# A change to a kernel

A Trainium2 kernel in Tile for eight cores. Each change is traced through the code before it is run; then its result is given, and at the end why.

## The inputs

From the reference program:

~~~python
kernel_name = 'mk_seq_postln_d1_jaxref_r8_1cb8d7'
~~~

The reference program's inputs, by name, type and shape, before any split over the cores:

~~~text
L0_attn_hidden_states: bfloat16 [4, 256, 256]
L0_attn_ln_w: bfloat16 [256]
L0_attn_ln_b: bfloat16 [256]
L0_attn_W_in: bfloat16 [256, 1288]
L0_attn_dt_bias: bfloat16 [8]
L0_attn_A_log: bfloat16 [8]
L0_attn_D: bfloat16 [8]
L0_attn_norm_w: bfloat16 [512]
L0_attn_W_out: bfloat16 [512, 256]
L0_attn_fc1_w: bfloat16 [256, 1024]
L0_attn_fc1_b: bfloat16 [1024]
L0_attn_fc2_w: bfloat16 [1024, 256]
L0_attn_fc2_b: bfloat16 [256]
L0_ffn_w_fc: bfloat16 [640, 256]
L0_ffn_w_proj: bfloat16 [256, 640]
~~~

## The kernel

This version passes the check below.

~~~python
import contextlib
import concourse.bass as bass
import concourse.tile as tile
from concourse import mybir
AF = mybir.ActivationFunctionType
OP = mybir.AluOpType
BF = mybir.dt.bfloat16
F32 = mybir.dt.float32
PSUM = bass.MemoryType.PSUM
EPS = 1e-5
def input_shard_spec():
    every = ("core_a", "core_b", "hbm")
    return {
        "L0_attn_hidden_states": (("core_a", "core_b"), None, None),
        "L0_ffn_w_fc": (every, None),
        "L0_ffn_w_proj": (every, None),
    }
def kernel(tc, ins, outs):
    nc = tc.nc
    x_in = ins["L0_attn_hidden_states"].ap()
    out = outs[0]
    V, S, G, T, Y = nc.vector, nc.scalar, nc.gpsimd, nc.tensor, nc.sync
    with contextlib.ExitStack() as st:
        sb = st.enter_context(tc.sbuf_pool(name="sb", bufs=1))
        ps = st.enter_context(tc.tile_pool(name="ps", bufs=1, space=PSUM))
        st.enter_context(tc.manual_schedule())
        def sbt(shape, dt, name):
            return sb.tile(shape, dt, name=name)
        def bank(n, name, dt=F32):
            return ps.tile([128, 512 if dt == F32 else 1024], dt, name=name, tag=f"b{n}")
        def mm(o, l, r, start=False, stop=False):
            T.matmul(o, l, r, start=start, stop=stop, skip_group_check=True)
        x2 = sbt([128, 2, 256], BF, "x2")
        W = sbt([128, 2, 776], BF, "W")
        Wz = sbt([128, 2, 512], BF, "Wz")
        F1 = sbt([128, 2, 1024], BF, "F1")
        Wo = sbt([128, 4, 256], BF, "Wo")
        F2 = sbt([128, 8, 256], BF, "F2")
        wfs = sbt([80, 256], BF, "wfs")
        wps = sbt([32, 640], BF, "wps")
        rows = sbt([128, 16], BF, "rows")
        lw = sbt([128, 128], BF, "lw")
        rowb = sbt([128, 8], BF, "rowb")
        lwb = sbt([128, 128], BF, "lwb")
        lwc = sbt([128, 128], BF, "lwc")
        rowd = sbt([128, 256], BF, "rowd")
        w_in = ins["L0_attn_W_in"].ap().rearrange("(c p) n -> p c n", p=128)
        asum = sbt([128, 2], F32, "asum")
        asums = sbt([128, 8, 2], F32, "asums")
        qloc = sbt([128, 320], BF, "qloc")
        qf = sbt([128, 2, 8, 80], BF, "qf")
        qp = sbt([128, 8, 160], BF, "qp")
        every = sbt([128, 8, 256], BF, "every")
        V.memset(lw[:], 0.0)
        V.memset(rows[:], 0.0)
        V.memset(lwb[:], 0.0)
        V.memset(rowb[:], 0.0)
        V.memset(lwc[:], 0.0)
        V.memset(rowd[:], 0.0)
        Y.dma_start(out=x2[:], in_=x_in[0].rearrange("(h p) f -> p h f", p=128))
        S.dma_start(out=lw[0:2, :], in_=ins["L0_attn_ln_w"].ap().rearrange("(k p) -> k p", p=128))
        S.dma_start(out=lw[2:4, :], in_=ins["L0_attn_ln_b"].ap().rearrange("(k p) -> k p", p=128))
        S.preload_act_table_set("natural_log_exp_and_others")
        Y.dma_start(out=wfs[:], in_=ins["L0_ffn_w_fc"].ap())
        Y.dma_start(out=wps[:], in_=ins["L0_ffn_w_proj"].ap())
        Y.dma_start(out=W[:], in_=w_in[:, :, 512:1288])
        Y.dma_start(out=Wz[:], in_=w_in[:, :, 0:512])
        Y.dma_start(out=F1[:], in_=ins["L0_attn_fc1_w"].ap().rearrange("(c p) n -> p c n", p=128))
        Y.dma_start(out=Wo[:], in_=ins["L0_attn_W_out"].ap().rearrange("(c p) n -> p c n", p=128))
        Y.dma_start(out=F2[:], in_=ins["L0_attn_fc2_w"].ap().rearrange("(c p) n -> p c n", p=128))
        onesb = sbt([128, 128], BF, "onesb")
        G.memset(onesb[:], 1.0)
        ident = sbt([128, 128], BF, "ident")
        G.affine_select(ident[:], onesb[:], pattern=[[-1, 128]], compare_op=OP.is_equal, fill=0.0,
                        base=0, channel_multiplier=1)
        G.dma_start(out=rows[0:1, 0:8], in_=ins["L0_attn_A_log"].ap().unsqueeze(0))
        G.dma_start(out=rows[0:1, 8:16], in_=ins["L0_attn_dt_bias"].ap().unsqueeze(0))
        tri = sbt([128, 128], BF, "tri")
        G.affine_select(tri[:], onesb[:], pattern=[[1, 128]], compare_op=OP.is_ge, fill=0.0,
                        base=0, channel_multiplier=-1)
        G.dma_start(out=rowb[0:1, 0:8], in_=ins["L0_attn_D"].ap().unsqueeze(0))
        G.dma_start(out=rowd[0:1, :], in_=ins["L0_attn_fc2_b"].ap().unsqueeze(0))
        G.dma_start(out=lwc[0:8, :], in_=ins["L0_attn_fc1_b"].ap().rearrange("(k p) -> k p", p=128))
        G.dma_start(out=lwb[0:4, :], in_=ins["L0_attn_norm_w"].ap().rearrange("(c p) -> c p", p=128))
        half_g = G.partition_id() % 2
        cc = st.enter_context(tc.collective(replica_groups=[list(range(8))], sems=7,
                                            shared_outs=[asums[:], qf[:], qp[:], every[:]]))
        xown = sbt([128, 256], BF, "xown")
        G.tensor_copy(xown[:], x2[:, bass.ds(half_g, 1), :].rearrange("p a f -> p (a f)"))
        epst = sbt([128, 1], F32, "epst")
        V.memset(epst[:], EPS)
        tab = sbt([128, 2], F32, "tab")
        V.memset(tab[:, 0:1], 0.0)
        V.memset(tab[:, 1:2], 1.0)
        mhalf = sbt([128, 1], F32, "mhalf")
        V.memset(mhalf[:], -0.5)
        onesf = sbt([128, 128], F32, "onesf")
        V.memset(onesf[:], 1.0)
        half_v = V.partition_id() % 2
        ident2 = sbt([128, 128], BF, "ident2")
        V.tensor_scalar(ident2[:], ident[:], 2.0, None, op0=OP.mult)
        maskn = sbt([128, 128], BF, "maskn")
        V.tensor_scalar(maskn[:], tri[:], 1.0, 30000.0, op0=OP.subtract, op1=OP.mult)
        stri = sbt([128, 128], BF, "stri")
        V.tensor_tensor(stri[:], onesb[:], tri[:], op=OP.subtract)
        sel0 = ident[:, 0:1].to_broadcast([128, 128])
        mask4 = maskn[:].unsqueeze(1).to_broadcast([128, 4, 128])
        sm = bank(0, "sm")
        seg = [bank(1 + g, f"seg{g}") for g in range(2)]
        pt = [bank(4, "ptp", BF), bank(3, "pto", BF)]
        wt = bank(5, "wt", BF)
        wb = bank(7, "wb")
        pm = bank(6, "pm")
        pA = pm[:, 256:264]
        def warm(n, b):
            for _ in range(n):
                mm(b[:], ident[:], onesb[:].unsqueeze(1).to_broadcast([128, 4, 128]), start=True, stop=True)
        warm(5, wb)
        mm(pA, sel0, rows[:, 0:8], start=True, stop=True)
        for g in range(2):
            mm(seg[g][:], ident[:], mask4, start=True)
        for c in range(2):
            T.transpose(wt[:, c * 80:(c + 1) * 80], wfs[:, c * 128:(c + 1) * 128], ident[0:80, 0:80])
        mm(sm[:, 112:116], lw[:], ident[:, 0:4], start=True, stop=True)
        for c in range(5):
            T.transpose(wt[:, 160 + c * 32:192 + c * 32], wps[:, c * 128:(c + 1) * 128], ident[0:32, 0:32])
        st6 = sbt([128, 2, 6], F32, "st6")
        mv1 = sbt([128, 2, 2], F32, "mv1")
        for t in range(2):
            V.bn_stats(st6[:, t, :], x2[:, t, :])
        for t in range(2):
            V.bn_aggr(mv1[:, t, :], st6[:, t, :])
        rs1 = sbt([128, 2], F32, "rs1")
        Aneg = sbt([128, 8], F32, "Aneg")
        S.activation(rs1[:], mv1[:, :, 1], AF.Ln, bias=epst[:])
        S.activation(rs1[:], rs1[:], AF.Exp, scale=-0.5)
        S.activation(Aneg[:], pA, AF.Exp)
        S.preload_act_table_set("softplus")
        wT = sbt([128, 320], BF, "wT")
        xn = sbt([128, 2, 256], BF, "xn")
        for t in range(2):
            V.tensor_scalar(xn[:, t, :], x2[:, t, :], mv1[:, t, 0:1], rs1[:, t:t + 1], op0=OP.subtract, op1=OP.mult)
        lnf = sbt([128, 4], F32, "lnf")
        V.tensor_copy(lnf[:], sm[:, 112:116])
        V.tensor_copy(wT[:], wt[:, 0:320])
        pd = bank(5, "pd")
        for t in range(2):
            for c in range(2):
                T.transpose(pt[1][:, (t * 2 + c) * 128:(t * 2 + c + 1) * 128], xn[:, t, c * 128:(c + 1) * 128], ident[:])
        for c in range(2):
            T.transpose(pt[0][:, c * 128:(c + 1) * 128], xn[:, 0, c * 128:(c + 1) * 128], ident[:])
        mm(pd[:, 0:16], sel0, rows[:, 8:16].unsqueeze(1).to_broadcast([128, 2, 8]), start=True)
        warm(2, wb)
        hso = sbt([128, 2, 128], BF, "hso")
        hsp = sbt([128, 2, 128], BF, "hsp")
        for c in range(2):
            V.tensor_scalar(hso[:, c, :], pt[1][:, bass.ds(half_v * 256 + c * 128, 128)], lnf[:, c:c + 1], lnf[:, 2 + c:3 + c],
                            op0=OP.mult, op1=OP.add)
            S.activation(hsp[:, c, :], pt[0][:, c * 128:(c + 1) * 128], AF.Identity,
                         bias=lnf[:, 2 + c:3 + c], scale=lnf[:, c:c + 1])
        V.tensor_scalar(Aneg[:], Aneg[:], -1.0, None, op0=OP.mult)
        halfm = sbt([128, 1], F32, "halfm")
        V.tensor_copy(halfm[:], tab[:, bass.ds(half_v, 1)])
        V.tensor_reduce(asum[:], wT[:].rearrange("p (w n) -> p w n", w=2), mybir.AxisListType.X, OP.add,
                        apply_absolute_value=True)
        Wc = sbt([128, 2, 4, 2, 64], BF, "Wc")
        for c in range(2):
            G.tensor_copy(Wc[:, c].rearrange("p k g n -> p g k n"),
                          W[:, c, 256:768].rearrange("p (g k n) -> p g k n", g=2, k=4))
        pxb = bank(4, "pxb")
        for t in (0, 1):
            for c in range(2):
                mm(pd[:, t * 8:t * 8 + 8], (hso, hsp)[t][:, c, :], W[:, c, 768:776], stop=(t == 1 and c == 1))
                if t == 1 and c == 0:
                    mm(pm[:, 0:256], ident2[:], xown[:], start=True)
        for c in range(2):
            mm(pxb[:, 256:384], hso[:, c, :], W[:, c, 0:128], start=(c == 0))
        for c in range(2):
            mm(pxb[:, 384:512], W[:, c, 128:256], hso[:, c, :])
        for c in range(2):
            mm(pxb[:, 0:256], hsp[:, c, :], W[:, c, 0:256], stop=(c == 1))
        mm(sm[:, 96:98], onesf[:], asum[:], start=True, stop=True)
        pc = bank(7, "pc")
        for k in range(4):
            for c in range(2):
                mm(pc[:, k * 128:(k + 1) * 128], Wc[:, c, k].rearrange("p g n -> p (g n)"), hso[:, c, :],
                   start=(k == 0 and c == 0), stop=(k == 3 and c == 1))
        dt = sbt([128, 16], F32, "dt")
        S.activation(dt[:], pd[:, 0:16], AF.Softplus)
        S.preload_act_table_set("exp_and_others")
        dtA = sbt([128, 2, 8], BF, "dtA")
        V.tensor_tensor(dtA[:], dt[:].rearrange("p (t h) -> p t h", t=2),
                        Aneg[:].unsqueeze(1).to_broadcast([128, 2, 8]), op=OP.mult)
        mm(sm[:, 48:56], sel0, rowb[:], start=True, stop=True)
        dtAn = sbt([128, 8], BF, "dtAn")
        V.tensor_scalar(dtAn[:], dtA[:, 0, :], -1.0, None, op0=OP.mult)
        mm(sm[:, 72:80], stri[:], dtA[:, 1, :], start=True, stop=True)
        xbs = sbt([128, 512], BF, "xbs")
        V.tensor_copy(xbs[:, 256:512], pxb[:, 256:512])
        ew = sbt([128, 8], F32, "ew")
        Db = sbt([128, 8], F32, "Db")
        xo = xbs[:, 256:384].rearrange("p (g q) -> p g q", g=2)
        xp = xbs[:, 0:128].rearrange("p (g q) -> p g q", g=2)
        CT = sbt([128, 4, 128], BF, "CT")
        V.tensor_copy(CT[:], pc[:].rearrange("p (k i) -> p k i", k=4))
        V.tensor_copy(xbs[:, 0:256], pxb[:, 0:256])
        S.activation(ew[:], sm[:, 72:80], AF.Exp)
        wp = sbt([128, 8], F32, "wp")
        V.scalar_tensor_tensor(wp[:], dt[:, 8:16], halfm[:], ew[:], op0=OP.mult, op1=OP.mult)
        asl = sbt([128, 2], F32, "asl")
        V.tensor_copy(asl[:], sm[:, 96:98])
        for g in range(2):
            for k in range(4):
                h = g * 4 + k
                mm(seg[g][:, k * 128:(k + 1) * 128], dtA[:, 0, h:h + 1].to_broadcast([128, 128]), tri[:])
            mm(seg[g][:], tri[:], dtAn[:, g * 4:g * 4 + 4].unsqueeze(2).to_broadcast([128, 4, 128]), stop=True)
        def headmul(eng, dst, src, sc):
            eng.tensor_tensor(dst, src.unsqueeze(2).to_broadcast([128, 2, 4, 64]),
                              sc.rearrange("p (g k) -> p g k", g=2).unsqueeze(3).to_broadcast([128, 2, 4, 64]),
                              op=OP.mult)
        th = sbt([128, 512], BF, "th")
        xdt = sbt([128, 2, 4, 64], BF, "xdt")
        headmul(G, xdt[:], xo, dt[:, 0:8])
        xw = sbt([128, 2, 4, 64], BF, "xw")
        headmul(G, xw[:], xp, wp[:])
        pg = [bank(3, "pg0"), bank(5, "pg1")]
        L = [sbt([128, 512], BF, f"L{g}") for g in range(2)]
        M = [sbt([128, 512], BF, f"M{g}") for g in range(2)]
        for g in range(2):
            mm(pg[g][:], xbs[g * 64:(g + 1) * 64, 384:512], CT[g * 64:(g + 1) * 64, :, :], start=True, stop=True)
            S.activation(L[g][:], seg[g][:], AF.Exp)
        S.activation(Db[:], sm[:, 48:56], AF.Copy)
        V.tensor_tensor(M[0][:], pg[0][:], L[0][:], op=OP.mult)
        V.tensor_tensor(M[1][:], pg[1][:], L[1][:], op=OP.mult)
        inc = cc.remote_dma_broadcast_einops(asums[:], asl[:], remote_sem=cc.sems[0], repeat="R p f -> S p R f")
        cc.wait_inc(cc.sems[0], inc, acquire=[asums[:]])
        pE = bank(7, "pE")
        for k in range(4):
            for g in range(2):
                h = g * 4 + k
                mm(pE[g * 64:(g + 1) * 64, k * 128:(k + 1) * 128], dtA[:, 0, h:h + 1].to_broadcast([128, 64]), tri[:],
                   start=(k == 0), stop=(k == 3))
        Dx = sbt([128, 2, 4, 64], BF, "Dx")
        headmul(G, Dx[:], xo, Db[:])
        E = sbt([128, 4, 128], BF, "E")
        S.activation(E[:], pE[:].rearrange("p (k i) -> p k i", k=4), AF.Exp)
        Ce = sbt([128, 4, 128], BF, "Ce")
        V.tensor_tensor(Ce[:], CT[:], E[:], op=OP.mult)
        S.preload_act_table_set("gelu_apprx_tanh_and_others")
        pz = bank(4, "pz")
        h1 = sbt([128, 8, 128], BF, "h1")
        ph = [bank(1, "ph0"), bank(2, "ph1")]
        def fc1(n):
            b, k = n // 4, n % 4
            for c in range(2):
                mm(ph[b][:, k * 128:(k + 1) * 128], F1[:, c, n * 128:(n + 1) * 128], hso[:, c, :],
                   start=(n == 0 and c == 0), stop=(k == 3 and c == 1))
        for n in range(4):
            fc1(n)
        for m in range(4):
            for c in range(2):
                mm(pz[:, m * 128:(m + 1) * 128], Wz[:, c, m * 128:(m + 1) * 128], hso[:, c, :],
                   start=(m == 0 and c == 0), stop=(m == 3 and c == 1))
        S.activation(th[:], pz[:], AF.Tanh, scale=0.5)
        pS = bank(7, "pS")
        for g in range(2):
            mm(pS[g * 64:(g + 1) * 64, 0:256], xbs[:, 128 + g * 64:192 + g * 64], xw[:, g].rearrange("p k q -> p (k q)"),
               start=True, stop=True)
        nb = sbt([128, 8], F32, "nb")
        mm(sm[:, 60:64], lwc[:], ident[:, 0:4], start=True)
        mm(sm[:, 56:60], lwb[:], ident[:, 0:4], stop=True)
        S.activation(nb[:], sm[:, 56:64], AF.Copy)
        for n in range(4):
            S.activation(h1[:, n, :], ph[0][:, n * 128:(n + 1) * 128], AF.Gelu_apprx_tanh, bias=nb[:, 4 + n:5 + n])
        Sp = sbt([128, 4, 64], BF, "Sp")
        V.tensor_copy(Sp[:], pS[:, 0:256].rearrange("p (k q) -> p k q", k=4))
        asr = sbt([128, 2], F32, "asr")
        V.tensor_reduce(asr[:], asums[:].rearrange("p r w -> p w r"), mybir.AxisListType.X, OP.add)
        zs = sbt([128, 512], BF, "zs")
        V.scalar_tensor_tensor(zs[:], th[:], 1.0, pz[:], op0=OP.add, op1=OP.mult)
        py = [bank(3, "py0"), bank(5, "py1")]
        def yt(g, k):
            return py[g][(k % 2) * 64:(k % 2 + 1) * 64, (k // 2) * 128:(k // 2 + 1) * 128]
        for g in range(2):
            for k in range(4):
                mm(yt(g, k), xdt[:, g, k, :], M[g][:, k * 128:(k + 1) * 128], start=(k < 2))
        mm(ph[1][:], lwc[:], ident[:, 4:8].unsqueeze(2).to_broadcast([128, 4, 128]), start=True)
        fc1(4)
        fc1(5)
        for g in range(2):
            for m in range(2):
                mm(py[g][:, m * 128:(m + 1) * 128], Dx[:, g, 2 * m:2 * m + 2, :].rearrange("p k q -> p (k q)"), ident[:])
        for g in range(2):
            gs = slice(g * 64, (g + 1) * 64)
            for k in range(4):
                mm(yt(g, k), Sp[gs, k, :], Ce[gs, k, :], stop=(k >= 2))
        fc1(6)
        fc1(7)
        S.activation(h1[:, 4:8, :], ph[1][:].rearrange("p (k i) -> p k i", k=4), AF.Gelu_apprx_tanh)
        N = 640 * 256
        thr = sbt([128, 4], F32, "thr")
        V.tensor_scalar(thr[:, 0:2], asr[:], 0.7 / N, 0.7e-5, op0=OP.mult, op1=OP.max)
        V.tensor_scalar(thr[:, 2:4], asr[:], -0.7 / N, -0.7e-5, op0=OP.mult, op1=OP.min)
        am = sbt([128, 2], F32, "am")
        ffs = sbt([128, 1], F32, "ffs")
        V.tensor_scalar(am[:], asr[:], 1.0 / N, 1e-5, op0=OP.mult, op1=OP.max)
        yg = sbt([128, 4, 128], BF, "yg")
        y2 = sbt([128, 4, 128], BF, "y2")
        sq = sbt([128, 256], BF, "sq")
        sst = sbt([128, 1], F32, "sst")
        for g in range(2):
            V.tensor_tensor(yg[:, 2 * g:2 * g + 2, :], py[g][:, 0:256].rearrange("p (m i) -> p m i", m=2),
                            zs[:, g * 256:(g + 1) * 256].rearrange("p (m i) -> p m i", m=2), op=OP.mult)
        for g in range(2):
            V.tensor_tensor(y2[:, 2 * g:2 * g + 2, :], yg[:, 2 * g:2 * g + 2, :], yg[:, 2 * g:2 * g + 2, :], op=OP.mult)
        for n in range(4):
            mm(pm[:, 0:256], h1[:, n, :], F2[:, n, :])
        mm(pm[:, 0:256], sel0, rowd[:])
        pq = bank(7, "pq")
        for n in range(4, 8):
            mm(pm[:, 0:256], h1[:, n, :], F2[:, n, :], stop=(n == 7))
            if n == 4:
                for c in range(4):
                    mm(pq[:, 0:1], y2[:, c, :], onesb[:, 0:1], start=(c == 0), stop=(c == 3))
        gt = sbt([128, 320], BF, "gt")
        lt = sbt([128, 320], BF, "lt")
        def ternary(w):
            ws = slice(w * 160, (w + 1) * 160)
            V.tensor_scalar(gt[:, ws], wT[:, ws], thr[:, w:w + 1], None, op0=OP.is_gt)
            V.tensor_scalar(lt[:, ws], wT[:, ws], thr[:, 2 + w:3 + w], None, op0=OP.is_lt)
            V.tensor_tensor(qloc[:, ws], gt[:, ws], lt[:, ws], op=OP.subtract)
        ternary(0)
        V.tensor_scalar(sst[:], pq[:, 0:1], 2048 * EPS, None, op0=OP.add)
        ternary(1)
        rms = sbt([128, 1], F32, "rms")
        for c in range(4):
            G.tensor_scalar(Wo[:, c, :], Wo[:, c, :], nb[:, c:c + 1], 512.0 ** 0.5, op0=OP.mult, op1=OP.mult)
        G.tensor_tensor(rms[:], sst[:], mhalf[:], op=OP.pow)
        inc = cc.remote_dma_broadcast_einops(qf[:], qloc[:, 0:160].rearrange("p (c f) -> p c f", c=2),
                                             remote_sem=cc.sems[1], repeat="R p c f -> S p c R f")
        cc.wait_inc(cc.sems[1], inc, acquire=[qf[:]])
        pmsb = sbt([128, 256], F32, "pmsb")
        S.activation(pmsb[:], pm[:, 0:256], AF.Copy)
        pa = bank(4, "pa")
        for c in range(4):
            mm(pa[:, 0:256], yg[:, c, :], Wo[:, c, :], start=(c == 0), stop=(c == 3))
        wb2 = bank(3, "wb2")
        warm(3, wb2)
        v = sbt([128, 256], F32, "v")
        vs = sbt([128, 1], F32, "vs")
        V.scalar_tensor_tensor(v[:], pa[:, 0:256], rms[:], pmsb[:], op0=OP.mult, op1=OP.add, accum_out=vs[:])
        vc = sbt([128, 256], BF, "vc")
        V.tensor_scalar(vc[:], v[:], 256.0, vs[:], op0=OP.mult, op1=OP.subtract)
        inc = cc.remote_dma_broadcast_einops(qp[:], qloc[:, 160:320], remote_sem=cc.sems[2], repeat="R p f -> S p R f")
        cc.wait_inc(cc.sems[2], inc, acquire=[qp[:]])
        G.tensor_scalar(ffs[:], am[:, 0:1], am[:, 0:1], 2.0 ** -16, op0=OP.mult, op1=OP.mult)
        G.tensor_tensor(ffs[:], ffs[:], am[:, 1:2], op=OP.mult)
        vm = sbt([128, 1], F32, "vm")
        G.tensor_scalar(vm[:], vs[:], -1.0 / 256, None, op0=OP.mult)
        px = bank(1, "px", BF)
        for c in range(2):
            T.transpose(px[:, c * 128:(c + 1) * 128], vc[:, c * 128:(c + 1) * 128], ident[:])
        vcT = sbt([128, 2, 128], BF, "vcT")
        V.tensor_copy(vcT[:], px[:, 0:256].rearrange("p (c i) -> p c i", c=2))
        ss2 = sbt([128, 1], F32, "ss2")
        rs2 = sbt([128, 1], F32, "rs2")
        S.activation(sq[:, 0:256], v[:], AF.Square, scale=-256.0, bias=vs[:], accum_out=ss2[:])
        x1 = sbt([128, 256], F32, "x1")
        fsc = sbt([128, 1], F32, "fsc")
        G.tensor_scalar(ss2[:], ss2[:], 2.0 ** -24, EPS, op0=OP.mult, op1=OP.add)
        G.tensor_tensor(rs2[:], ss2[:], mhalf[:], op=OP.pow)
        G.tensor_scalar(fsc[:], rs2[:], rs2[:], ffs[:], op0=OP.mult, op1=OP.mult)
        G.tensor_scalar(x1[:], v[:], vm[:], rs2[:], op0=OP.add, op1=OP.mult)
        h2 = sbt([128, 5, 128], BF, "h2")
        pf = [bank(2, "pf0"), bank(5, "pf1")]
        for n in range(5):
            b, o = (0, n) if n < 2 else (1, n - 2)
            dst = pf[b][:, o * 128:(o + 1) * 128]
            for c in range(2):
                mm(dst, qf[:, c].rearrange("p r f -> p (r f)")[:, n * 128:(n + 1) * 128], vcT[:, c, :], start=(o == 0 and c == 0),
                   stop=(n in (1, 4) and c == 1))
        warm(3, wb2)
        r2 = sbt([128, 5, 128], BF, "r2")
        S.activation(r2[:, 2:5, :], pf[1][:, 0:384].rearrange("p (a b) -> p a b", a=3), AF.Relu)
        S.preload_act_table_set("natural_log_exp_and_others")
        V.tensor_scalar(r2[:, 0:2, :], pf[0][:, 0:256].rearrange("p (a b) -> p a b", a=2), 0.0, None, op0=OP.max)
        V.tensor_tensor(h2[:, 0:2, :], r2[:, 0:2, :], r2[:, 0:2, :], op=OP.mult)
        V.tensor_tensor(h2[:, 2:5, :], r2[:, 2:5, :], r2[:, 2:5, :], op=OP.mult)
        pz2 = bank(7, "pz2")
        for n in range(5):
            mm(pz2[:, 0:256], h2[:, n, :], qp[:, :, n * 32:(n + 1) * 32], start=(n == 0), stop=(n == 4))
        v2 = sbt([128, 256], F32, "v2")
        V.scalar_tensor_tensor(v2[:], pz2[:, 0:256], fsc[:], x1[:], op0=OP.mult, op1=OP.add)
        st3 = sbt([128, 6], F32, "st3")
        V.bn_stats(st3[:], v2[:])
        mv3 = sbt([128, 2], F32, "mv3")
        V.bn_aggr(mv3[:], st3[:])
        rs3 = sbt([128, 1], F32, "rs3")
        S.activation(rs3[:], mv3[:, 1:2], AF.Ln, bias=epst[:])
        S.activation(rs3[:], rs3[:], AF.Exp, scale=-0.5)
        mine = sbt([128, 256], BF, "mine")
        V.tensor_scalar(mine[:], v2[:], mv3[:, 0:1], rs3[:], op0=OP.subtract, op1=OP.mult)
        outp = out.rearrange("b (h p) f -> p (b h) f", p=128)
        Y.dma_start(out=outp[:, 0, :], in_=mine[:])
        incs = []
        for p in range(4):
            rs = slice(p * 32, (p + 1) * 32)
            incs.append(cc.remote_dma_broadcast_einops(every[rs], mine[rs, :], remote_sem=cc.sems[3 + p],
                                                       repeat="R p f -> S p R f"))
        for p in range(4):
            rs = slice(p * 32, (p + 1) * 32)
            cc.wait_inc(cc.sems[3 + p], incs[p], acquire=[every[rs]])
            (S, Y)[p % 2].dma_start(out=outp[rs, 1:8, :], in_=every[rs, 1:8, :])
~~~

## The check

Each version is built for the chip and then run in the instruction-level simulator with its race detector on. The run must end, and the outputs must be finite and agree with the reference within bounds. A version can fail by a data race, a semaphore race, a deadlock, NaN or inf, wrong values, a read of memory that it has not written, or a refusal by the build. The simulator fills memory that was never written with NaN and refuses most reads of bytes that still belong to an earlier tile. Tile gives a tile its slot at its first write; tiles of one tag take their slots in the order in which the code first writes them, while other ready work may be reordered; a deadlock over slots is found when the kernel is built.

## Change 1, to the kernel above

~~~diff
--- before.py
+++ after.py
@@ -223,27 +223,27 @@
         headmul(G, xdt[:], xo, dt[:, 0:8])
         xw = sbt([128, 2, 4, 64], BF, "xw")
         headmul(G, xw[:], xp, wp[:])
-        pg = [bank(3, "pg0"), bank(5, "pg1")]
-        L = [sbt([128, 512], BF, f"L{g}") for g in range(2)]
-        M = [sbt([128, 512], BF, f"M{g}") for g in range(2)]
-        for g in range(2):
-            mm(pg[g][:], xbs[g * 64:(g + 1) * 64, 384:512], CT[g * 64:(g + 1) * 64, :, :], start=True, stop=True)
-            S.activation(L[g][:], seg[g][:], AF.Exp)
-        S.activation(Db[:], sm[:, 48:56], AF.Copy)
-        V.tensor_tensor(M[0][:], pg[0][:], L[0][:], op=OP.mult)
-        V.tensor_tensor(M[1][:], pg[1][:], L[1][:], op=OP.mult)
-        inc = cc.remote_dma_broadcast_einops(asums[:], asl[:], remote_sem=cc.sems[0], repeat="R p f -> S p R f")
-        cc.wait_inc(cc.sems[0], inc, acquire=[asums[:]])
         pE = bank(7, "pE")
         for k in range(4):
             for g in range(2):
                 h = g * 4 + k
                 mm(pE[g * 64:(g + 1) * 64, k * 128:(k + 1) * 128], dtA[:, 0, h:h + 1].to_broadcast([128, 64]), tri[:],
                    start=(k == 0), stop=(k == 3))
+        pg = [bank(3, "pg0"), bank(5, "pg1")]
+        L = [sbt([128, 512], BF, f"L{g}") for g in range(2)]
+        M = [sbt([128, 512], BF, f"M{g}") for g in range(2)]
+        for g in range(2):
+            mm(pg[g][:], xbs[g * 64:(g + 1) * 64, 384:512], CT[g * 64:(g + 1) * 64, :, :], start=True, stop=True)
+            S.activation(L[g][:], seg[g][:], AF.Exp)
+        E = sbt([128, 4, 128], BF, "E")
+        S.activation(E[:], pE[:].rearrange("p (k i) -> p k i", k=4), AF.Exp)
+        S.activation(Db[:], sm[:, 48:56], AF.Copy)
+        V.tensor_tensor(M[0][:], pg[0][:], L[0][:], op=OP.mult)
+        V.tensor_tensor(M[1][:], pg[1][:], L[1][:], op=OP.mult)
+        inc = cc.remote_dma_broadcast_einops(asums[:], asl[:], remote_sem=cc.sems[0], repeat="R p f -> S p R f")
+        cc.wait_inc(cc.sems[0], inc, acquire=[asums[:]])
         Dx = sbt([128, 2, 4, 64], BF, "Dx")
         headmul(G, Dx[:], xo, Db[:])
-        E = sbt([128, 4, 128], BF, "E")
-        S.activation(E[:], pE[:].rearrange("p (k i) -> p k i", k=4), AF.Exp)
         Ce = sbt([128, 4, 128], BF, "Ce")
         V.tensor_tensor(Ce[:], CT[:], E[:], op=OP.mult)
         S.preload_act_table_set("gelu_apprx_tanh_and_others")
@@ -269,41 +269,49 @@
         nb = sbt([128, 8], F32, "nb")
         mm(sm[:, 60:64], lwc[:], ident[:, 0:4], start=True)
         mm(sm[:, 56:60], lwb[:], ident[:, 0:4], stop=True)
-        S.activation(nb[:], sm[:, 56:64], AF.Copy)
         for n in range(4):
             S.activation(h1[:, n, :], ph[0][:, n * 128:(n + 1) * 128], AF.Gelu_apprx_tanh, bias=nb[:, 4 + n:5 + n])
         Sp = sbt([128, 4, 64], BF, "Sp")
         V.tensor_copy(Sp[:], pS[:, 0:256].rearrange("p (k q) -> p k q", k=4))
         asr = sbt([128, 2], F32, "asr")
         V.tensor_reduce(asr[:], asums[:].rearrange("p r w -> p w r"), mybir.AxisListType.X, OP.add)
-        zs = sbt([128, 512], BF, "zs")
-        V.scalar_tensor_tensor(zs[:], th[:], 1.0, pz[:], op0=OP.add, op1=OP.mult)
-        py = [bank(3, "py0"), bank(5, "py1")]
-        def yt(g, k):
-            return py[g][(k % 2) * 64:(k % 2 + 1) * 64, (k // 2) * 128:(k // 2 + 1) * 128]
-        for g in range(2):
-            for k in range(4):
-                mm(yt(g, k), xdt[:, g, k, :], M[g][:, k * 128:(k + 1) * 128], start=(k < 2))
-        mm(ph[1][:], lwc[:], ident[:, 4:8].unsqueeze(2).to_broadcast([128, 4, 128]), start=True)
-        fc1(4)
-        fc1(5)
-        for g in range(2):
-            for m in range(2):
-                mm(py[g][:, m * 128:(m + 1) * 128], Dx[:, g, 2 * m:2 * m + 2, :].rearrange("p k q -> p (k q)"), ident[:])
-        for g in range(2):
-            gs = slice(g * 64, (g + 1) * 64)
-            for k in range(4):
-                mm(yt(g, k), Sp[gs, k, :], Ce[gs, k, :], stop=(k >= 2))
-        fc1(6)
-        fc1(7)
-        S.activation(h1[:, 4:8, :], ph[1][:].rearrange("p (k i) -> p k i", k=4), AF.Gelu_apprx_tanh)
         N = 640 * 256
         thr = sbt([128, 4], F32, "thr")
         V.tensor_scalar(thr[:, 0:2], asr[:], 0.7 / N, 0.7e-5, op0=OP.mult, op1=OP.max)
         V.tensor_scalar(thr[:, 2:4], asr[:], -0.7 / N, -0.7e-5, op0=OP.mult, op1=OP.min)
         am = sbt([128, 2], F32, "am")
         ffs = sbt([128, 1], F32, "ffs")
-        V.tensor_scalar(am[:], asr[:], 1.0 / N, 1e-5, op0=OP.mult, op1=OP.max)
+        V.tensor_copy(nb[:], sm[:, 56:64])
+        gt = sbt([128, 320], BF, "gt")
+        lt = sbt([128, 320], BF, "lt")
+        ws = [slice(w * 160, (w + 1) * 160) for w in range(2)]
+        def compare(w):
+            V.tensor_scalar(gt[:, ws[w]], wT[:, ws[w]], thr[:, w:w + 1], None, op0=OP.is_gt)
+            V.tensor_scalar(lt[:, ws[w]], wT[:, ws[w]], thr[:, 2 + w:3 + w], None, op0=OP.is_lt)
+        def share(w):
+            V.tensor_tensor(qloc[:, ws[w]], gt[:, ws[w]], lt[:, ws[w]], op=OP.subtract)
+        compare(0)
+        zs = sbt([128, 512], BF, "zs")
+        V.scalar_tensor_tensor(zs[:], th[:], 1.0, pz[:], op0=OP.add, op1=OP.mult)
+        py = [bank(3, "py0"), bank(5, "py1")]
+        def yt(g, k):
+            return py[g][(k % 2) * 64:(k % 2 + 1) * 64, (k // 2) * 128:(k // 2 + 1) * 128]
+        for g in range(2):
+            for k in range(4):
+                mm(yt(g, k), xdt[:, g, k, :], M[g][:, k * 128:(k + 1) * 128], start=(k < 2))
+        for g in range(2):
+            for m in range(2):
+                mm(py[g][:, m * 128:(m + 1) * 128], Dx[:, g, 2 * m:2 * m + 2, :].rearrange("p k q -> p (k q)"), ident[:])
+        for g in range(2):
+            gs = slice(g * 64, (g + 1) * 64)
+            for k in range(4):
+                mm(yt(g, k), Sp[gs, k, :], Ce[gs, k, :], stop=(k >= 2))
+        mm(ph[1][:], lwc[:], ident[:, 4:8].unsqueeze(2).to_broadcast([128, 4, 128]), start=True)
+        fc1(4)
+        fc1(5)
+        fc1(6)
+        fc1(7)
+        S.activation(h1[:, 4:8, :], ph[1][:].rearrange("p (k i) -> p k i", k=4), AF.Gelu_apprx_tanh)
         yg = sbt([128, 4, 128], BF, "yg")
         y2 = sbt([128, 4, 128], BF, "y2")
         sq = sbt([128, 256], BF, "sq")
@@ -311,39 +319,38 @@
         for g in range(2):
             V.tensor_tensor(yg[:, 2 * g:2 * g + 2, :], py[g][:, 0:256].rearrange("p (m i) -> p m i", m=2),
                             zs[:, g * 256:(g + 1) * 256].rearrange("p (m i) -> p m i", m=2), op=OP.mult)
+        share(0)
         for g in range(2):
             V.tensor_tensor(y2[:, 2 * g:2 * g + 2, :], yg[:, 2 * g:2 * g + 2, :], yg[:, 2 * g:2 * g + 2, :], op=OP.mult)
         for n in range(4):
             mm(pm[:, 0:256], h1[:, n, :], F2[:, n, :])
         mm(pm[:, 0:256], sel0, rowd[:])
+        pa = bank(4, "pa")
         pq = bank(7, "pq")
+        def out_proj(c):
+            mm(pa[:, 0:256], yg[:, c, :], Wo[:, c, :], start=(c == 0), stop=(c == 3))
+        for c in range(4):
+            G.tensor_scalar(Wo[:, c, :], Wo[:, c, :], nb[:, c:c + 1], 512.0 ** 0.5, op0=OP.mult, op1=OP.mult)
+        out_proj(0)
+        out_proj(1)
         for n in range(4, 8):
             mm(pm[:, 0:256], h1[:, n, :], F2[:, n, :], stop=(n == 7))
             if n == 4:
                 for c in range(4):
                     mm(pq[:, 0:1], y2[:, c, :], onesb[:, 0:1], start=(c == 0), stop=(c == 3))
-        gt = sbt([128, 320], BF, "gt")
-        lt = sbt([128, 320], BF, "lt")
-        def ternary(w):
-            ws = slice(w * 160, (w + 1) * 160)
-            V.tensor_scalar(gt[:, ws], wT[:, ws], thr[:, w:w + 1], None, op0=OP.is_gt)
-            V.tensor_scalar(lt[:, ws], wT[:, ws], thr[:, 2 + w:3 + w], None, op0=OP.is_lt)
-            V.tensor_tensor(qloc[:, ws], gt[:, ws], lt[:, ws], op=OP.subtract)
-        ternary(0)
-        V.tensor_scalar(sst[:], pq[:, 0:1], 2048 * EPS, None, op0=OP.add)
-        ternary(1)
-        rms = sbt([128, 1], F32, "rms")
-        for c in range(4):
-            G.tensor_scalar(Wo[:, c, :], Wo[:, c, :], nb[:, c:c + 1], 512.0 ** 0.5, op0=OP.mult, op1=OP.mult)
-        G.tensor_tensor(rms[:], sst[:], mhalf[:], op=OP.pow)
+        out_proj(2)
+        out_proj(3)
         inc = cc.remote_dma_broadcast_einops(qf[:], qloc[:, 0:160].rearrange("p (c f) -> p c f", c=2),
                                              remote_sem=cc.sems[1], repeat="R p c f -> S p c R f")
         cc.wait_inc(cc.sems[1], inc, acquire=[qf[:]])
+        V.tensor_scalar(sst[:], pq[:, 0:1], 2048 * EPS, None, op0=OP.add)
+        V.tensor_scalar(am[:], asr[:], 1.0 / N, 1e-5, op0=OP.mult, op1=OP.max)
+        compare(1)
+        share(1)
+        rms = sbt([128, 1], F32, "rms")
+        G.tensor_tensor(rms[:], sst[:], mhalf[:], op=OP.pow)
         pmsb = sbt([128, 256], F32, "pmsb")
         S.activation(pmsb[:], pm[:, 0:256], AF.Copy)
-        pa = bank(4, "pa")
-        for c in range(4):
-            mm(pa[:, 0:256], yg[:, c, :], Wo[:, c, :], start=(c == 0), stop=(c == 3))
         wb2 = bank(3, "wb2")
         warm(3, wb2)
         v = sbt([128, 256], F32, "v")
~~~

### Trace

1. The diff in order.
 - Hunk 1a: `pE` (tag b7) and its eight matmuls move ahead of `pg` (tags b3, b5), `L` and `M`.
 - Hunk 1b: `E` and its Exp move ahead of `Db`, the `M` products and the asums broadcast on `cc.sems[0]`.
 - Hunk 2a: `S.activation(nb[:], sm[:, 56:64], AF.Copy)` goes; `V.tensor_copy(nb[:], sm[:, 56:64])` appears later, after `thr`.
 - Hunk 2b: `ternary` is split into `compare` and `share`; `gt`, `lt` and `compare(0)` move before `zs`.
 - Hunk 2c: in banks 3 and 5 the Dx and Sp matmuls go ahead of the bank 2 bias matmul and `fc1(4)` to `fc1(7)`.
 - Hunk 3a: `share(0)` sits between `yg` and `y2`; the Wo scaling, `pa` (tag b4) and `out_proj` move up among the fc2 matmuls.
 - Hunk 3b: `sst`, `am`, `compare(1)`, `share(1)` and `rms` move after the `cc.sems[1]` broadcast and wait.

2. Hunk 1a. Does `pE` take bank 7 while `pc` is still needed? The reader of `pc` is `V.tensor_copy(CT[:], pc[:].rearrange(...))`, printed above the hunk, so the tag's order is `wb`, `pc`, `pE`, `pS`, `pq`, the same as before. The operands `dtA` and `tri` are written earlier. For g=0, k=0 the output is partitions 0..63, columns 0..127, with start; g=1, k=0 is partitions 64..127, also with start. At k=1 no start is given and the columns are new. The Trainium skill's PSUM page says a first matmul clears bits over the bank and the quadrants written, and the halves use different quadrants. Neither half disturbs the other.

3. Hunk 1b. The Exp for `E` still comes after `S.preload_act_table_set("exp_and_others")` and before the gelu preload. Its only consumer, `Ce`, stays behind it. `Db` is read by `headmul(G, Dx[:], xo, Db[:])`, still after the copy. No semaphore number changes. Closed.

4. Hunk 2a. The lines in their new order are:
 `nb = sbt([128, 8], F32, "nb")`
 `mm(sm[:, 60:64], lwc[:], ident[:, 0:4], start=True)`
 `mm(sm[:, 56:60], lwb[:], ident[:, 0:4], stop=True)`
 `S.activation(h1[:, n, :], ph[0][...], AF.Gelu_apprx_tanh, bias=nb[:, 4 + n:5 + n])` for n = 0..3
 then `Sp`, `asr`, `thr`, and only then `V.tensor_copy(nb[:], sm[:, 56:64])`.
 Who writes `nb` before the first gelu? At n=0 the read is `nb[:, 4:5]`, at n=1 `nb[:, 5:6]`, at n=3 `nb[:, 7:8]`. `nb` appears on the left of no line between its `sbt` call and this loop. The pool has bufs=1 and the name is unique, so no earlier tile of that name leaves bytes for it.

5. Could the later copy be ordered ahead of the gelus? Dependencies are found from the access history in the order the code is traced. When the gelu is traced, `nb` has no writer, so there is no read-after-write edge; when the copy is traced it finds four readers and becomes a write that follows them. The code also enters `tc.manual_schedule()`, and nothing in the text puts the copy in front. The recorded order therefore makes the copy wait for the gelus, the reverse of what the values need. Four reads of one column each, over 128 partitions, meet a tile that has not been written. This failure does not depend on timing between queues.

6. The copy itself: VectorE reading fp32 PSUM into fp32 SBUF is legal, and the eight columns `sm[:, 56:64]` are written by the two matmuls above it. Its later readers, the Wo scalings with `nb[:, c:c + 1]`, c = 0..3, come after it. Only the gelu biases are exposed.

7. Hunk 2b. `compare(0)` reads `wT[:, 0:160]`, `thr[:, 0:1]` and `thr[:, 2:3]`; both `thr` lines are printed above it. `share(0)` writes `qloc[:, 0:160]` from `gt` and `lt`, before the `qf` send reads it. `compare(1)` uses columns 160..319, `thr[:, 1:2]` and `thr[:, 3:4]`; `share(1)` precedes the `qp` send. The new list `ws` shadows nothing used elsewhere.

8. Hunk 2c. In `py[0]`, k=0 and k=1 carry start and cover partitions 0..63 and 64..127, columns 0..127; k=2 and 3 write columns 128..255 without start, where bits are clear. Dx then adds at full height, and the last Sp matmuls stop at k=2 and 3. The accumulation per bank is unchanged. For bank 2, the bias matmul with start is still first and `fc1(4)` to `fc1(7)` add to it. `ph[0]` in bank 1 is not touched. This closes.

9. Hunk 3a. `pa` takes tag b4 after `pz`; its readers, the tanh into `th` and the `zs` line, both precede it. `Wo` is scaled for c = 0..3 on GpSimd before `out_proj(0)`, and `yg` is complete. Interleaving with `pm` (bank 6) and `pq` (bank 7) crosses no bank, so the start at c=0 clears only bank 4. `pq` follows `pS`, whose reader `Sp` is earlier.

10. Hunk 3b. Does the moved `rms` or `share(1)` sit in a cycle with the `cc.sems[1]` wait? The send needs only `qloc[:, 0:160]`, written by `share(0)` on every core before it. `share(1)` writes the other 160 columns, so it does not overlap the send's source. `sst` precedes `rms`, `rms` precedes `v`, and `am` precedes `ffs`. No cycle appears.

11. Weighing. Banks, accumulation groups and the exchanges hold. The gelu loop reads `nb[:, 4:8]` before the first write of `nb`, on every core and every schedule that honours the recorded order. The forecast is a refused read of unwritten memory at the first gelu; a NaN in `h1` would be the same fault seen later, and a refusal at build for a tile without a slot is the less likely form.

Verdict before the run: it reads memory that it has not written, or goes out of bounds (chance of passing: 3 in 100).

### Result

The version read memory that it had not written, or went out of bounds.

~~~text
concourse.bass_interp.WorkerFailure: Worker process crashed during simulation: 1 (exit code 1), 2 (exit code 1), 3 (exit code 1), 4 (exit code 1), 5 (exit code 1), 6 (exit code 1), 7 (exit code 1), 8 (exit code 1)
Worker 1 raised RuntimeError: Attempt to read data for sbuf tensor nb_354 (id: 68) accessed memory that's uninitialized
(The other workers' errors are in this exception's `raised`, and on stderr.)
~~~

## Trying a fix

Steps 4 and 5 found it: the message's `nb_354` is `nb`, whose columns 4 to 7 the gelu biases read before `V.tensor_copy` writes them. The copy must precede that loop; it can stay on VectorE, directly after the two `sm` matmuls.

~~~diff
--- before.py
+++ after.py
@@ -270,4 +270,5 @@
         mm(sm[:, 60:64], lwc[:], ident[:, 0:4], start=True)
         mm(sm[:, 56:60], lwb[:], ident[:, 0:4], stop=True)
+        V.tensor_copy(nb[:], sm[:, 56:64])
         for n in range(4):
             S.activation(h1[:, n, :], ph[0][:, n * 128:(n + 1) * 128], AF.Gelu_apprx_tanh, bias=nb[:, 4 + n:5 + n])
@@ -282,5 +283,4 @@
         am = sbt([128, 2], F32, "am")
         ffs = sbt([128, 1], F32, "ffs")
-        V.tensor_copy(nb[:], sm[:, 56:64])
         gt = sbt([128, 320], BF, "gt")
         lt = sbt([128, 320], BF, "lt")
~~~

The copy now follows both matmuls that fill `sm[:, 56:64]` and precedes all four gelu reads and the Wo scalings. VectorE reaches it after `Ce`; the matmuls it awaits depend on nothing later on VectorE, so no cycle arises. No tile, bank or semaphore count is added. The remaining risk is a second fault hidden behind the early stop, in the moved `pa`, `share` or exchange lines; steps 7 to 10 argue against one. Chance of passing: 93 in 100.

The patched version passed the check.

The pass confirms that writing `nb` before the gelu loop removes the refused read, and that nothing else stops the simulated run; the patched version was not run on a chip. The patch cures the fault and keeps the copy on VectorE. It gives up only the copy's later place in that queue: it now stands ahead of `Sp`, `asr` and `thr`. The two edits were run together, so neither is proven alone.

## Why change 1 failed

The rule that decides the case is the check's: memory that has not been written may as a rule not be read as an activation's bias operand. Tile derives dependencies from accesses in traced order, so a write traced after its readers never becomes their producer. Before the change, `S.activation(nb[:], sm[:, 56:64], AF.Copy)` directly above the loop protected these reads.

A chip would be harmed (not run): by the code, the bias operand would be whatever bytes lay in that SBUF slot, in place of the fc1 bias, so `h1[:, 0:4, :]` would be wrong.

The trace in hindsight. The forecast was right. Steps 4 and 5 decided it and hold: step 4 asked who writes the bias tile before the first gelu, and step 5 ruled out that the later copy could be ordered ahead.

Of the three forms that step 11 weighed, the result was the refused read, in simulation. The changes examined in steps 2, 3 and 7 to 10 remain in the patched version, so in the simulator they did no harm. The order that step 2 gives for tag b7 stops short of `pz2`, which comes last before and after the change.

To carry over. When a change moves a tile's producing copy down the code or to another engine, list every reader of that tile, bias and scale operands included, and check that each still comes after the write in traced order.
